# A change to a kernel

A Trainium2 kernel in Tile for eight cores. Each change is traced through the code before it is run; then its result is given, and at the end why.

## The inputs

From the reference program:

~~~python
kernel_name = 'mk_adaln_ffn_d1_seqx_r4_6d815f'
~~~

The reference program's inputs, by name, type and shape, before any split over the cores:

~~~text
x: bfloat16 [64, 64, 256]
cond_512: bfloat16 [64, 128]
L0_cond_down_project: bfloat16 [256, 64]
L0_cond_down_gamma: bfloat16 [128, 64]
L0_cond_down_beta: bfloat16 [128, 64]
L0_cond_up_project: bfloat16 [64, 256]
L0_cond_up_gamma: bfloat16 [128, 256]
L0_cond_up_beta: bfloat16 [128, 256]
L0_ffn_attn_norm_w: bfloat16 [256]
L0_ffn_ffn_norm_w: bfloat16 [256]
L0_ffn_qkv_w: bfloat16 [256, 1536]
L0_ffn_qkv_b: bfloat16 [1536]
L0_ffn_proj_w: bfloat16 [1024, 256]
L0_ffn_proj_b: bfloat16 [256]
L0_ffn_attn_sink: bfloat16 [16]
L0_ffn_gate_w: bfloat16 [256, 32]
L0_ffn_gate_b: bfloat16 [32]
L0_ffn_W_up: bfloat16 [32, 256, 512]
L0_ffn_W_down: bfloat16 [32, 256, 256]
~~~

## The kernel

This version passes the check below.

~~~python
import numpy as np
import concourse.bass as bass
from concourse import mybir
from concourse.libnrt import PhysicalAddress, get_dma_mask_from_physical, logical_to_physical_core_id
BF = mybir.dt.bfloat16
F16 = mybir.dt.float16
F32 = mybir.dt.float32
AF = mybir.ActivationFunctionType
ALU = mybir.AluOpType
AX = mybir.AxisListType
def input_shard_spec():
    ax = ("core_a", "core_b", "hbm")
    return {"x": (ax, None, None), "cond_512": (ax, None)}
def const_tables():
    pos = np.arange(64, dtype=np.float32) / 32.0
    inv = (1.0 / 150000.0 ** (np.arange(0, 64, 2, dtype=np.float32) / 64.0)).astype(np.float32)
    f = inv[:, None] * pos[None, :]
    cos = np.repeat(np.cos(f), 2, axis=0)
    sin = np.repeat(np.sin(f), 2, axis=0)
    cos = np.concatenate([cos, cos], 0)
    sin = np.concatenate([sin, sin], 0)
    rope = np.stack([cos, sin, cos / 8, sin / 8, sin / 8, -cos / 8], 1)
    ident = np.eye(128, dtype=np.float32)
    q = np.arange(128) % 64
    mask = np.where(np.arange(64)[None, :] > q[:, None], -1e30, 0.0).astype(np.float32)
    tri = (np.arange(128)[:, None] < np.arange(32)[None, :]).astype(np.float32)
    ev = np.arange(128, dtype=np.float32)[:, None]
    iota = np.broadcast_to(np.arange(128, dtype=np.float32)[None, :], (128, 128))
    return np.concatenate([ident, rope.reshape(128, 384), mask, tri, ev, iota], 1).astype(np.float32)
def bc(ap, axis, n):
    a = ap.unsqueeze(axis)
    shp = list(a.shape)
    shp[axis] = n
    return a.to_broadcast(shp)
def kernel(tc, ins, outs):
    nc = tc.nc
    E = 32
    x, cond = ins["x"], ins["cond_512"]
    L = {k[3:]: v for k, v in ins.items() if k.startswith("L0_")}
    import contextlib
    with contextlib.ExitStack() as st:
        wp = st.enter_context(tc.sbuf_pool(name="wp", bufs=1))
        bp = st.enter_context(tc.sbuf_pool(name="bp", bufs=1))
        sp = st.enter_context(tc.sbuf_pool(name="sp", bufs=2))
        pp = st.enter_context(tc.psum_pool(name="pp", bufs=3))
        cur = [0]
        nc.scalar.preload_act_table_set("natural_log_exp_and_others") if hasattr(nc.scalar, "preload_act_table_set") else nc.preload_act_table_set("natural_log_exp_and_others")
        def bank(dt=F32, shape=(128, 512), g=None):
            return pp.tile(list(shape), dt, name=f"bk{cur[0] if g is None else g}")
        def W(shape, dt, name):
            return wp.tile(list(shape), dt, name=name)
        ya = pp.tile([128, 4, 256], F32, name="ya", bufs=1)
        ones = W([128, 128], BF, "ones")
        nc.vector.memset(ones[:], 1.0)
        for _ in range(7):
            nc.tensor.matmul(ya[:, 0:2, :].rearrange("p i n -> p (i n)"), ones[:], bc(ones[:], 1, 4), start=True, stop=True, skip_group_check=True)
        x_sb = bp.tile([128, 4, 256], BF, name="x_sb")
        cond_sb = W([8, 128], BF, "cond_sb")
        ctab = W([128, 128], F32, "ctab")
        ctr = bp.tile([128, 609], F32, name="big")
        dgb = W([128, 2, 64], BF, "dgb")
        ugb = W([128, 2, 256], BF, "ugb")
        pd = W([128, 2, 64], BF, "pd")
        pu = W([128, 256], BF, "pu")
        wq = W([128, 2, 512], BF, "wq")
        wqs = bp.tile([128, 4096], BF, name="yT")
        wqv = wqs[:, 0:2048].rearrange("p (k n) -> p k n", k=2)
        qbv = W([1, 256], BF, "qbv")
        wo = W([128, 8, 256], BF, "wo")
        wg = W([128, 2, 32], BF, "wg")
        gb = W([1, 32], BF, "gb")
        wup = W([128, E, 2, 512], BF, "wup")
        wdn = W([128, E, 2, 256], BF, "wdn")
        tabs = nc.inline_tensor(const_tables(), name="ctabs")
        qkvb = L["ffn_qkv_b"]
        vr = W([24, 64], BF, "vr")
        nr = W([6, 128], BF, "nr")
        srow = W([1, 16], BF, "srow")
        nc.sync.dma_start(out=x_sb[:], in_=x[:, :, :].flatten().rearrange("(i p d) -> p i d", p=128, d=256))
        nc.scalar.dma_start(out=cond_sb[:], in_=cond[:, :])
        nc.sync.dma_start(out=ctab[:, 0:128], in_=tabs[:, 0:128])
        nc.sync.dma_start(out=ctr[:], in_=tabs[:, 128:737])
        nc.scalar.dma_start(out=dgb[:, 0, :], in_=L["cond_down_gamma"][:, :])
        nc.scalar.dma_start(out=dgb[:, 1, :], in_=L["cond_down_beta"][:, :])
        nc.scalar.dma_start(out=pd[:], in_=L["cond_down_project"][:, :].rearrange("(k p) h -> p k h", p=128))
        nc.sync.dma_start(out=ugb[:, 0, :], in_=L["cond_up_gamma"][:, :])
        nc.sync.dma_start(out=ugb[:, 1, :], in_=L["cond_up_beta"][:, :])
        nc.sync.dma_start(out=pu[0:64, :], in_=L["cond_up_project"][:, :])
        nc.sync.dma_start(out=pu[64:128, :], in_=L["cond_up_project"][:, :])
        nc.sync.dma_start(out=wqv, in_=L["ffn_qkv_w"][:, 0:1024].rearrange("(k p) n -> p k n", p=128))
        nc.sync.dma_start(out=wq[:], in_=L["ffn_qkv_w"][:, 1024:1536].rearrange("(k p) n -> p k n", p=128))
        nc.gpsimd.dma_start(out=nr[0:2, :], in_=L["ffn_attn_norm_w"][:].rearrange("(k p) -> k p", p=128))
        nc.gpsimd.dma_start(out=nr[2:4, :], in_=L["ffn_ffn_norm_w"][:].rearrange("(k p) -> k p", p=128))
        nc.gpsimd.dma_start(out=nr[4:6, :], in_=L["ffn_proj_b"][:].rearrange("(k p) -> k p", p=128))
        nc.gpsimd.dma_start(out=vr[:], in_=qkvb[:].rearrange("(r d) -> r d", d=64))
        nc.gpsimd.dma_start(out=srow[:], in_=L["ffn_attn_sink"][:].unsqueeze(0))
        nc.gpsimd.dma_start(out=qbv[:], in_=qkvb[1280:1536].unsqueeze(0))
        nc.gpsimd.dma_start(out=gb[:], in_=L["ffn_gate_b"][:].unsqueeze(0))
        wov = L["ffn_proj_w"][:, :].rearrange("(g h r d) n -> h d g r n", g=2, h=2, r=4)
        for hh in range(2):
            for g in range(2):
                nc.sync.dma_start(out=wo[hh * 64:hh * 64 + 64, g * 4:g * 4 + 4, :], in_=wov[hh][:, g])
        nc.sync.dma_start(out=wg[:], in_=L["ffn_gate_w"][:, :].rearrange("(k p) n -> p k n", p=128))
        for e in range(0, E, 4):
            nc.sync.dma_start(out=wup[:, e:e + 4].rearrange("p e k n -> p (e k) n"),
                              in_=L["ffn_W_up"][e:e + 4].rearrange("e (k p) n -> p (e k) n", p=128))
            nc.sync.dma_start(out=wdn[:, e:e + 4].rearrange("p e k n -> p (e k) n"),
                              in_=L["ffn_W_down"][e:e + 4].rearrange("e (k p) n -> p (e k) n", p=128))
        idb = W([128, 128], BF, "idb")
        idh = W([128, 128], F16, "idh")
        rope = W([128, 6, 64], F16, "rope")
        maskt = W([128, 64], BF, "maskt")
        nc.vector.tensor_copy(idb[:], ctab[:, 0:128])
        nc.gpsimd.tensor_copy(idh[:], ctab[:, 0:128])
        nc.gpsimd.tensor_copy(rope[:].rearrange("p a b -> p (a b)"), ctr[:, 0:384])
        nc.gpsimd.tensor_copy(maskt[:], ctr[:, 384:448])
        S0, S1, S2, N1, ST = 20, 17, 13, 76, 4
        SS = S1 + S2
        trib = W([32, 32], BF, "trib")
        nc.gpsimd.tensor_copy(trib[:], ctr[0:32, 448:480])
        iop = W([32, N1], F32, "iop")
        nc.gpsimd.tensor_scalar(iop[:], ctr[0:32, 481:481 + N1], 1.0, None, op0=ALU.add)
        evb = W([32, 1], BF, "evb")
        nc.gpsimd.tensor_copy(evb[:], ctr[0:32, 480:481])
        tvb = W([32, 4], BF, "tvb")
        for i in range(4):
            nc.gpsimd.memset(tvb[:, i:i + 1], float(i))
        onesf = W([128, 128], F32, "onesf")
        nc.vector.memset(onesf[:], 1.0)
        nhalf = W([128, 1], F32, "nhalf")
        nc.vector.memset(nhalf[:], -0.5)
        vrr = W([24, 64], BF, "vrr")
        v2_ = vr[:].rearrange("p (j t) -> p t j", t=2)
        r2_ = vrr[:].rearrange("p (j t) -> p t j", t=2)
        nc.gpsimd.tensor_scalar(r2_[:, 0], v2_[:, 1], -1.0, None, op0=ALU.mult)
        nc.gpsimd.tensor_copy(r2_[:, 1], v2_[:, 0])
        wkr = W([128, 2, 256], BF, "wkr")
        for k in range(2):
            src = wq[:, k, 0:256].rearrange("p (j t) -> p t j", t=2)
            dst = wkr[:, k, :].rearrange("p (j t) -> p t j", t=2)
            nc.gpsimd.tensor_scalar(dst[:, 0], src[:, 1], -1.0, None, op0=ALU.mult)
            nc.gpsimd.tensor_copy(dst[:, 1], src[:, 0])
        wqp = W([128, 2, 8, 128], BF, "wqp")
        condT = W([128, 8], BF, "condT")
        t = bank(BF, (128, 1024))
        nc.tensor.transpose(t[:, 0:8], cond_sb[:], idb[0:8, 0:8])
        nc.vector.tensor_copy(condT[:], t[:, 0:8])
        xT = W([128, 2, 512], BF, "xT")
        t = bank(BF, (128, 1024))
        for k in range(2):
            for i in range(4):
                nc.tensor.transpose(t[:, k * 512 + i * 128:k * 512 + i * 128 + 128], x_sb[:, i, k * 128:k * 128 + 128], idb[:])
        for k in range(2):
            nc.scalar.copy(xT[:, k, :], t[:, k * 512:k * 512 + 512])
        cdx = sp.tile([128, 8, 64], BF, name=f"ab{cur[0]}", bufs=2)
        nc.vector.tensor_copy(cdx[:], bc(condT[:], 2, 64))
        wd = sp.tile([128, 2, 8, 64], BF, name=f"pT{cur[0]}", bufs=1)
        dbb = sp.tile([128, 8, 64], BF, name=f"kt{cur[0]}", bufs=2)
        for hb in range(2):
            t = bank()
            t4 = t[:].rearrange("p (b two h) -> p b two h", b=4, two=2)
            for b in range(4):
                bb = hb * 4 + b
                nc.tensor.matmul(t[:, b * 128:b * 128 + 128], condT[:, bb:bb + 1].to_broadcast([128, 128]),
                                 dgb[:].rearrange("p a h -> p (a h)"), start=True, stop=True)
            nc.vector.tensor_tensor(wd[:, :, hb * 4:hb * 4 + 4, :], bc(pd[:], 2, 4), bc(t4[:, :, 0, :], 1, 2), op=ALU.mult)
            nc.scalar.copy(dbb[:, hb * 4:hb * 4 + 4, :], t4[:, :, 1, :])
        act = W([128, 4, 64], BF, "act")
        t = bank()
        for i in range(4):
            for par in range(2):
                b = 2 * i + par
                o = t[par * 64:par * 64 + 64, i * 64:i * 64 + 64]
                for n, lhs in enumerate([wd[:, 0, b, :], wd[:, 1, b, :], dbb[:, b, :], dbb[:, b, :]]):
                    nc.tensor.matmul(o, lhs, xT[:, n % 2, b * 64:b * 64 + 64], start=(n == 0), stop=(n == 3))
        nc.scalar.activation(act[:].rearrange("p i t -> p (i t)"), t[:, 0:256], AF.Relu)
        h0 = bp.tile([128, 2, 512], F32, name="h0")
        wu = sp.tile([128, 4, 256], BF, name="p20", bufs=1)
        ubb = sp.tile([128, 4, 256], BF, name="p21", bufs=1)
        for i in range(4):
            t = bank()
            nc.tensor.matmul(t[:], cdx[:, 2 * i:2 * i + 2, :].rearrange("p a h -> p (a h)"),
                             ugb[:].rearrange("p a h -> p (a h)"), start=True, stop=True)
            nc.vector.tensor_tensor(wu[:, i, :], pu[:], t[:, 0:256], op=ALU.mult)
            nc.scalar.copy(ubb[:, i, :], t[:, 256:512])
        for par in range(2):
            t = bank()
            t4 = t[:].rearrange("p (d i q) -> p d i q", d=2, i=4)
            ph = slice(par * 64, par * 64 + 64)
            for d in range(2):
                nc.tensor.matmul(t4[:, d], idb[:], xT[:, d, :].rearrange("p (i a q) -> p a i q", a=2, q=64)[:, par],
                                 start=(d == 0), stop=False, skip_group_check=True)
            for d in range(2):
                for i in range(4):
                    for lhs in (wu, ubb):
                        nc.tensor.matmul(t4[:, d, i, :], lhs[ph, i, d * 128:d * 128 + 128],
                                         act[ph, i, :], start=False, stop=True, skip_group_check=True)
            for d in range(2):
                o = h0[:, d, :].rearrange("p (i a q) -> p a i q", a=2, q=64)[:, par]
                if par == 0:
                    nc.scalar.copy(o, t4[:, d])
                else:
                    nc.vector.tensor_copy(o, t4[:, d])
        vec = W([128, 26], F32, "vec")
        t = bank(BF, (128, 1024))
        for hh in range(2):
            nc.tensor.transpose(t[hh * 64:hh * 64 + 64, 0:24], vr[:], idb[0:24, 0:24])
            nc.tensor.transpose(t[hh * 64:hh * 64 + 64, 24:48], vrr[:], idb[0:24, 0:24])
        nc.tensor.transpose(t[:, 48:54], nr[:], idb[0:6, 0:6])
        t2 = bank()
        for hh in range(2):
            nc.tensor.matmul(t2[hh * 64:hh * 64 + 64, 0:16], ones[0:1, 0:64], srow[:], start=True, stop=True)
        nc.tensor.matmul(t2[:, 16:48], ones[0:1, :], gb[:], start=True, stop=True)
        for hh in range(2):
            hs = slice(hh * 64, hh * 64 + 64)
            nc.vector.tensor_copy(vec[hs, 0:8].rearrange("p (g r) -> p g r", g=2),
                                  t[hs, 0:16].rearrange("p (g h r) -> p h g r", g=2, h=2)[:, hh])
            nc.vector.tensor_copy(vec[hs, 8:10], t[hs, 16 + hh:20:2])
            nc.vector.tensor_copy(vec[hs, 10:12], t[hs, 40 + hh:44:2])
            nc.vector.tensor_copy(vec[hs, 18:26].rearrange("p (g r) -> p g r", g=2),
                                  t2[hs, 0:16].rearrange("p (g h r) -> p h g r", g=2, h=2)[:, hh])
        nc.vector.tensor_copy(vec[:, 12:18], t[:, 48:54])
        gbb = W([128, 32], F32, "gbb")
        nc.vector.tensor_copy(gbb[:], t2[:, 16:48])
        qbf = vec[:, 0:8]
        kbf = [vec[:, 8:10], vec[:, 10:12]]
        nwf = vec[:, 12:16].rearrange("p (a k) -> p a k", a=2)
        pbf = vec[:, 16:18]
        sinkf = vec[:, 18:26]
        for k in range(2):
            for g in range(2):
                nc.vector.tensor_copy(wqp[:, k, g * 4:g * 4 + 4, :].rearrange("p r (h d) -> p r h d", h=2),
                                      wqv[:, k, g * 512:g * 512 + 512].rearrange("p (h r d) -> p r h d", h=2, r=4))
        wgs = W([128, 2, 32], F32, "wgs")
        for k in range(2):
            nc.gpsimd.tensor_scalar(wgs[:, k, :], wg[:, k, :], nwf[:, 1, k:k + 1], None, op0=ALU.mult)
        epsc = W([128, 1], F32, "epsc")
        nc.gpsimd.memset(epsc[:], 1e-5)
        rst = {}
        rtok = {}
        def rms_a(src, g, fast=True, tok=False, mid=None):
            cur[0] = g
            ts = slice(g * 256, g * 256 + 256)
            sq = sp.tile([128, 2, 256], BF, name=f"sq{g}", bufs=1)
            if False:
                nc.scalar.activation(sq[:], src[:, :, ts], AF.Square, scale=1.0 / 16)
            else:
                for k in range(2):
                    nc.scalar.activation(sq[:, k, :], src[:, k, ts], AF.Square, scale=1.0 / 16)
            t = bank()
            if fast:
                if tok:
                    for j in range(2):
                        for k in range(2):
                            nc.tensor.matmul(t[:, 256 + j:257 + j], sq[:, k, j * 128:j * 128 + 128], ones[:, 0:1], start=(k == 0), stop=(k == 1))
                    rs = rtok[g] = sp.tile([128, 2], F32, name=f"rs{g}", bufs=1)
                    nc.scalar.activation(rs[:], t[:, 256:258], AF.Ln, bias=epsc[:])
                    nc.scalar.activation(rs[:], rs[:], AF.Exp, scale=-0.5)
                    if mid:
                        mid()
                for k in range(2):
                    nc.tensor.matmul(t[:, 0:256], ones[:], sq[:, k, :], start=(k == 0), stop=(k == 1))
                rb = sp.tile([128, 256], F32, name=f"dg{g}", bufs=1)
                nc.scalar.activation(rb[:], t[:, 0:256], AF.Ln, bias=epsc[:])
                nc.scalar.activation(rb[:], rb[:], AF.Exp, scale=-0.5)
                rst[g] = rb
                return
            for j in range(2):
                for k in range(2):
                    nc.tensor.matmul(t[:, 256 + j:257 + j], sq[:, k, j * 128:j * 128 + 128], ones[:, 0:1], start=(k == 0), stop=(k == 1))
            rs = sp.tile([128, 2], F32, name=f"rs{g}", bufs=1)
            nc.vector.tensor_scalar(rs[:], t[:, 256:258], 1e-5, None, op0=ALU.add)
            nc.gpsimd.tensor_tensor(rs[:], rs[:], nhalf[:].to_broadcast([128, 2]), op=ALU.pow)
            rst[g] = rtok[g] = rs
        def rms_b(src, out, wsel, g, fast=True, eng=None, part=None):
            cur[0] = g
            ts = slice(g * 256, g * 256 + 256)
            if fast or part == 1:
                rb = rst[g]
            else:
                dg = sp.tile([128, 256], F32, name=f"dg{g}", bufs=1)
                for j in range(2):
                    nc.vector.tensor_scalar(dg[:, j * 128:j * 128 + 128], ctab[:, 0:128], rst[g][:, j:j + 1], None, op0=ALU.mult)
                rb = bank()
                for j in range(2):
                    nc.tensor.matmul(rb[:, j * 128:j * 128 + 128], onesf[:], dg[:, j * 128:j * 128 + 128], start=True, stop=True)
                rst[g] = rb
            if part == 0:
                return
            if eng is not None:
                for k in range(2):
                    eng.tensor_tensor(out[:, k, ts], xw[:, k, :], rb[:, 0:256], op=ALU.mult)
                return
            for k in range(2):
                nc.vector.scalar_tensor_tensor(out[:, k, ts], src[:, k, ts], nwf[:, wsel, k:k + 1], rb[:, 0:256], op0=ALU.mult, op1=ALU.mult)
        hT = bp.tile([128, 2, 512], F16, name="hT")
        h2 = bp.tile([128, 2, 512], F16, name="h2")
        v_sb = W([128, 4, 256], F16, "v_sb")
        kr = W([128, 2, 2, 512], F16, "kr")
        qr = bp.tile([128, 8, 2, 512], F16, name="big")
        yT = bp.tile([128, 4096], F16, name="yT")[:].rearrange("p (c t) -> p c t", c=8)
        x2 = h0
        kst, qst = {}, {}
        def k_mm(g, gp):
            cur[0] = g
            ts = slice(g * 256, g * 256 + 256)
            ab = sp.tile([128, 2, 256], F16, name=f"ab{g}", bufs=2)
            t = bank()
            for w in range(2):
                for k in range(2):
                    lhs = wq[:, k, gp * 128:gp * 128 + 128] if w == 0 else wkr[:, k, gp * 128:gp * 128 + 128]
                    nc.tensor.matmul(t[:, w * 256:w * 256 + 256], lhs, hT[:, k, ts], start=(k == 0), stop=(k == 1))
            for w in range(2):
                nc.scalar.activation(ab[:, w, :], t[:, w * 256:w * 256 + 256], AF.Identity, bias=kbf[w][:, gp:gp + 1])
            kst[g, gp] = ab
        def k_rope(g, gp):
            ts = slice(g * 256, g * 256 + 256)
            ab = kst[g, gp]
            for s in range(2):
                tt = sp.tile([128, 2, 256], F16, name=f"kt{g}", bufs=2)
                nc.vector.tensor_tensor(tt[:].rearrange("p w (b t) -> p w b t", b=4), ab[:].rearrange("p w (b t) -> p w b t", b=4),
                                        bc(rope[:, 2 + 2 * s:4 + 2 * s, :], 2, 4), op=ALU.mult)
                nc.vector.tensor_tensor(kr[:, gp, s, ts], tt[:, 0, :], tt[:, 1, :], op=ALU.add)
        def q_mm(g, c0):
            cur[0] = g
            ts = slice(g * 256, g * 256 + 256)
            t = bank()
            qa = qst[g, c0] = sp.tile([128, 2, 256], F16, name=f"qa{g}", bufs=2 + 2 * g)
            for c in (c0, c0 + 1):
                for k in range(2):
                    nc.tensor.matmul(t[:, (c - c0) * 256:(c - c0) * 256 + 256], wqp[:, k, c, :], hT[:, k, ts], start=(k == 0), stop=(k == 1))
            for c in (c0, c0 + 1):
                nc.scalar.activation(qa[:, c - c0, :], t[:, (c - c0) * 256:(c - c0) * 256 + 256], AF.Identity, bias=qbf[:, c:c + 1])
        def q_rope(g, c0):
            ts = slice(g * 256, g * 256 + 256)
            qa = qst[g, c0]
            for c in (c0, c0 + 1):
                nc.vector.tensor_tensor(qr[:, c, :, ts].rearrange("p s (b t) -> p s b t", b=4),
                                        bc(qa[:, c - c0, :].rearrange("p (b t) -> p b t", b=4), 1, 2),
                                        bc(rope[:, 0:2, :], 2, 4), op=ALU.mult)
        def vpart(g):
            cur[0] = g
            t = bank()
            for i in (2 * g, 2 * g + 1):
                o = t[:, (i % 2) * 256:(i % 2) * 256 + 256]
                for k in range(2):
                    nc.tensor.matmul(o, hT[:, k, i * 128:i * 128 + 128], wq[:, k, 256:512], start=(k == 0), stop=False)
                nc.tensor.matmul(o, ones[0:1, :], qbv[:], start=False, stop=True)
            nc.scalar.copy(v_sb[:, 2 * g:2 * g + 2, :], t[:].rearrange("p (i n) -> p i n", i=2))
        p2s = {}
        sst = {}
        def qk(b):
            cur[0] = b // 4
            if b % 2 == 0:
                p2s[b // 2] = sp.tile([128, 8, 2, 64], F16, name=f"p2{cur[0]}", bufs=1)
            S = bank(F32, (128, 8, 64))
            nc.tensor.matmul(S[:].rearrange("p c k -> p (c k)"), idb[:], bc(maskt[:], 1, 8), start=True, stop=False, skip_group_check=True)
            for c in range(8):
                for s in range(2):
                    for hh in range(2):
                        hs = slice(hh * 64, hh * 64 + 64)
                        nc.tensor.matmul(S[hs, c, :], qr[hs, c, s, b * 64:b * 64 + 64], kr[hs, c // 4, s, b * 64:b * 64 + 64],
                                         start=False, stop=True, skip_group_check=True)
            sst[b] = dict(S=S)
        def smax(*bs):
            for b in bs:
                cur[0] = b // 4
                mx = sst[b]["mx"] = sp.tile([128, 8], F32, name=f"mx{cur[0]}", bufs=3)
                nc.vector.tensor_reduce(mx[:], sst[b]["S"][:], axis=AX.X, op=ALU.max)
            for b in bs:
                cur[0] = b // 4
                mx = sst[b]["mx"]
                nc.vector.tensor_tensor(mx[:], mx[:], sinkf, op=ALU.max)
                es = sst[b]["es"] = sp.tile([128, 8], F32, name=f"es{cur[0]}", bufs=3)
                nc.gpsimd.tensor_tensor(es[:], sinkf, mx[:], op=ALU.subtract)
        def sexp(*bs):
            for b in bs:
                cur[0] = b // 4
                mx = sst[b]["mx"]
                dd = sp.tile([128, 512], F32, name=f"dd{cur[0]}", bufs=2)
                nc.vector.tensor_tensor(dd[:].rearrange("p (c k) -> p c k", c=8), sst[b]["S"][:], bc(mx[:], 2, 64), op=ALU.subtract)
                es = sst[b]["es"]
                pe = sst[b]["pe"] = sp.tile([128, 8, 64], F16, name=f"pe{cur[0]}", bufs=3 - cur[0])
                nc.scalar.activation(pe[:].rearrange("p c k -> p (c k)"), dd[:], AF.Exp)
                nc.scalar.activation(es[:], es[:], AF.Exp)
        def snorm(*bs, split=False):
            sms = []
            for b in bs:
                cur[0] = b // 4
                sm = sp.tile([128, 8], F32, name=f"sm{cur[0]}", bufs=2)
                nc.vector.tensor_reduce(sm[:], sst[b]["pe"][:], axis=AX.X, op=ALU.add)
                sms.append(sm)
            for b, sm in zip(bs, sms):
                nc.vector.tensor_tensor(sm[:], sm[:], sst[b]["es"][:], op=ALU.add)
            for b, sm in zip(bs, sms):
                nc.vector.reciprocal(sm[:], sm[:])
            for b, sm in zip(bs, sms):
                eng = nc.vector if split and b % 2 else nc.gpsimd
                eng.tensor_tensor(p2s[b // 2][:, :, b % 2, :], sst[b]["pe"][:], bc(sm[:], 2, 64), op=ALU.mult)
        pTs = {}
        def turnp(i):
            cur[0] = i // 2
            p2 = p2s[i]
            pT = pTs[i] = sp.tile([128, 8, 128], F16, name=f"pT{cur[0]}", bufs=1)
            t = bank(F16, (128, 1024))
            ts = (t, bank(F16, (128, 1024)) if i == 1 else t)
            for c in range(8):
                nc.tensor.transpose(ts[c // 4][:, c * 128:c * 128 + 128], p2[:, c].rearrange("p a k -> p (a k)"), idh[:])
            for gp in range(2):
                t = ts[gp]
                cp = nc.vector.tensor_copy if gp and i == 1 else nc.scalar.copy
                cp(pT[:, gp * 4:gp * 4 + 4].rearrange("p c t -> p (c t)"), t[:, gp * 512:gp * 512 + 512])
        def attend(i):
            cur[0] = i // 2
            pT = pTs[i]
            for par in range(2):
                yp = bank()
                y4 = yp[:].rearrange("p (g r q) -> p g r q", g=2, r=4)
                ps = slice(par * 64, par * 64 + 64)
                for gp in range(2):
                    for hh in range(2):
                        nc.tensor.matmul(y4[hh * 64:hh * 64 + 64, gp], v_sb[ps, i, (2 * gp + hh) * 64:(2 * gp + hh) * 64 + 64],
                                         pT[ps, gp * 4:gp * 4 + 4, hh * 64:hh * 64 + 64], start=True, stop=True, skip_group_check=True)
                b = 2 * i + par
                cp = nc.vector.tensor_copy if par and i == 1 else nc.scalar.copy
                cp(yT[:, :, b * 64:b * 64 + 64], yp[:].rearrange("p (c q) -> p c q", c=8))
        msk = W([128, 4, 32], BF, "msk")
        cw = W([128, 4, 32], BF, "cw")
        cT = W([32, 512], BF, "cT")
        acb = W([32, 4], BF, "acb")
        slot = W([32, 6], F32, "slot")
        sel0 = W([32, 2, S0], BF, "sel0")
        sel1 = W([32, 4, N1], BF, "sel1")
        CF = S0 + SS
        csel = W([128, CF + N1], F32, "csel")
        L1 = 2 * S0
        LF = L1 + 2 * SS
        LN = LF + 2 * N1
        lst = W([1, LN + 8], mybir.dt.int32, "lst")
        pst = {}
        def proj_mm(i, ds=(0, 1)):
            g = i // 2
            cur[0] = g
            if g not in pst:
                pst[g] = bank()
            t = pst[g]
            for d in ds:
                o = t[:, d * 256 + (i % 2) * 128:d * 256 + (i % 2) * 128 + 128]
                for c in range(8):
                    nc.tensor.matmul(o, wo[:, c, d * 128:d * 128 + 128], yT[:, c, i * 128:i * 128 + 128], start=(c == 0), stop=(c == 7))
        def proj_x2(g):
            ts = slice(g * 256, g * 256 + 256)
            t = pst[g]
            for d in range(2):
                nc.vector.scalar_tensor_tensor(x2[:, d, ts], t[:, d * 256:d * 256 + 256], pbf[:, d:d + 1], h0[:, d, ts], op0=ALU.add, op1=ALU.add)
        def residual(g):
            for i in (2 * g, 2 * g + 1):
                for d in range(2):
                    o = ya[:, i, d * 128:d * 128 + 128]
                    nc.tensor.matmul(o, x2[:, d, i * 128:i * 128 + 128], ctab[:, 0:128], start=(i % 2 == 0 and d == 0), stop=True, skip_group_check=True)
                    nc.tensor.matmul(o, xT[:, d, i * 128:i * 128 + 128], idb[:], start=False, stop=True, skip_group_check=True)
        gst = {}
        def gate_raw(g, js=(0, 1)):
            cur[0] = g
            if ("raw", g) not in gst:
                gst["raw", g] = bank()
            lg = gst["raw", g]
            for i in (2 * g + j for j in js):
                o = lg[:, (i % 2) * 32:(i % 2) * 32 + 32]
                for k in range(2):
                    nc.tensor.matmul(o, x2[:, k, i * 128:i * 128 + 128], wgs[:, k, :], start=(k == 0), stop=(k == 1))
        def gate_a(g, fill=None):
            cur[0] = g
            lg = gst["raw", g]
            lgs = sp.tile([128, 2, 32], F32, name=f"lgs{g}", bufs=1)
            m8 = sp.tile([128, 2, 8], F32, name=f"m8{g}", bufs=1)
            for j in range(2):
                nc.vector.scalar_tensor_tensor(lgs[:, j, :], lg[:, j * 32:j * 32 + 32], rtok[g][:, j:j + 1], gbb[:], op0=ALU.mult, op1=ALU.add)
            gi = slice(2 * g, 2 * g + 2)
            for j in range(2):
                nc.vector.max(m8[:, j, :], lgs[:, j, :])
            nc.vector.tensor_tensor(msk[:, gi, :], lgs[:], bc(m8[:, :, 3], 2, 32), op=ALU.is_ge)
            t = bank()
            for j in range(2):
                nc.tensor.matmul(t[0:32, j:j + 1], msk[:, 2 * g + j, :], ones[:, 0:1], start=True, stop=True)
            if fill:
                fill[0]()
            nc.vector.tensor_scalar(acb[:, gi], t[0:32, 0:2], 0.5, None, op0=ALU.is_ge)
            gd = sp.tile([128, 2, 32], F32, name=f"gd{g}", bufs=1)
            nc.vector.tensor_tensor(gd[:], lgs[:], bc(m8[:, :, 0], 2, 32), op=ALU.subtract)
            nc.scalar.activation(gd[:], gd[:], AF.Exp)
            gst[g] = gd
            if fill:
                fill[1]()
        def gate_b(g, fill=None):
            cur[0] = g
            gi = slice(2 * g, 2 * g + 2)
            rk = bank()
            a0, a1 = acb[:, 2 * g:2 * g + 1], acb[:, 2 * g + 1:2 * g + 2]
            nc.tensor.matmul(rk[0:32, 0:2], trib[:], acb[:, gi], start=True, stop=g == 1, skip_group_check=True)
            if g == 0:
                nc.tensor.matmul(rk[0:32, 1:2], ones[0:32, 0:32], a0, start=False, stop=True, skip_group_check=True)
                nc.tensor.matmul(rk[0:32, 2:3], ones[0:32, 0:32], a0, start=False, stop=True, skip_group_check=True)
                nc.tensor.matmul(rk[0:32, 2:3], ones[0:32, 0:32], a1, start=False, stop=True, skip_group_check=True)
                nc.vector.scalar_tensor_tensor(slot[:, 4:6], rk[0:32, 0:2], 1.0, acb[:, gi], op0=ALU.add, op1=ALU.mult)
                nc.vector.tensor_tensor(sel0[:], bc(iop[:, 0:S0], 1, 2), bc(slot[:, 4:6], 2, S0), op=ALU.is_equal)
                if fill:
                    fill()
                lists(sel0, [0, 1], 0, 0, S0)
                nc.vector.tensor_scalar(ov[:], rk[0:32, 2:3], -float(S0), 0.0, op0=ALU.add, op1=ALU.max)
                nc.gpsimd.tensor_scalar(slot[:, 0:2], slot[:, 4:6], -float(S0), None, op0=ALU.add)
                nc.gpsimd.tensor_scalar(ov[:], ov[:], 1.0, None, op0=ALU.add)
            else:
                nc.vector.scalar_tensor_tensor(slot[:, 2:3], rk[0:32, 0:1], ov[:], acb[:, 2:3], op0=ALU.add, op1=ALU.mult)
                nc.vector.scalar_tensor_tensor(slot[:, 3:4], rk[0:32, 1:2], 1.0, acb[:, 3:4], op0=ALU.add, op1=ALU.mult)
                nc.vector.tensor_tensor(sel1[:, 0:3, 0:S1], bc(iop[:, 0:S1], 1, 3), bc(slot[:, 0:3], 2, S1), op=ALU.is_equal)
                nc.vector.tensor_tensor(sel1[:, 3, 0:S2], iop[:, 0:S2], slot[:, 3:4].to_broadcast([32, S2]), op=ALU.is_equal)
                if fill:
                    fill()
                lists(sel1, range(3), L1, 0, S1, S2)
        def gate_c0(g):
            if ("gs", g) in gst:
                return
            gd = gst[g]
            nc.vector.tensor_tensor(gd[:], gd[:], msk[:, 2 * g:2 * g + 2, :], op=ALU.mult)
            gs = gst["gs", g] = sp.tile([128, 2], F32, name=f"gs{g}", bufs=1)
            nc.vector.tensor_reduce(gs[:], gd[:], axis=AX.X, op=ALU.add)
        def gate_c(g):
            cur[0] = g
            gi = slice(2 * g, 2 * g + 2)
            gd = gst[g]
            gate_c0(g)
            gs = gst["gs", g]
            nc.vector.reciprocal(gs[:], gs[:])
            nc.vector.tensor_tensor(cw[:, gi, :], gd[:], bc(gs[:], 2, 32), op=ALU.mult)
            t = bank(BF, (128, 1024))
            for j in range(2):
                nc.tensor.transpose(t[0:32, j * 128:j * 128 + 128], cw[:, 2 * g + j, :], idb[:])
            nc.vector.tensor_copy(cT[:, g * 256:g * 256 + 256], t[0:32, 0:256])
        def gate_d(g):
            cur[0] = g
            if g == 0:
                weights(sel0, [0, 1], 0, 0, S0)
            else:
                weights(sel1, range(3), S0, 0, S1, S2)
        ov = W([32, 1], F32, "ov")
        def lists(sel, tiles, base, lo, hi, more=0):
            m = hi - lo
            n = m + more
            t = bank()
            for q in range(2):
                for j, i in enumerate(tiles):
                    nc.tensor.matmul(t[0:1, q * n:q * n + m], evb[:] if q == 0 else tvb[:, i:i + 1], sel[:, i, lo:hi],
                                     start=(j == 0), stop=(j == len(tiles) - 1))
                if more:
                    nc.tensor.matmul(t[0:1, q * n + m:q * n + n], evb[:] if q == 0 else tvb[:, 3:4], sel[:, 3, 0:more], start=True, stop=True)
            nc.vector.tensor_copy(lst[:, base + 2 * lo:base + 2 * (lo + n)].rearrange("p (s q) -> p q s", q=2),
                                  t[0:1, 0:2 * n].rearrange("p (q s) -> p q s", q=2))
        def weights(sel, tiles, base, lo, hi, more=0):
            m = hi - lo
            n = m + more
            t = bank()
            for j, i in enumerate(tiles):
                nc.tensor.matmul(t[:, 0:m], cT[:, i * 128:i * 128 + 128], sel[:, i, lo:hi], start=(j == 0), stop=(j == len(tiles) - 1))
            if more:
                nc.tensor.matmul(t[:, m:n], cT[:, 384:512], sel[:, 3, 0:more], start=True, stop=True)
            if lo:
                nc.vector.tensor_copy(csel[:, base + lo:base + lo + n], t[:, 0:n])
            else:
                h = hi if base == 0 else ST
                nc.vector.tensor_scalar(csel[:, base:base + h], t[:, 0:h], 0.5, None, op0=ALU.mult)
                if h < n:
                    nc.vector.tensor_copy(csel[:, base + h:base + n], t[:, h:n])
        wupf = wup[:].rearrange("p e k n -> p e (k n)")
        wdnf = wdn[:].rearrange("p e k n -> p e (k n)")
        PE = mybir.EngineType.PE
        def mg():
            st_["r"] += 1
            return 0 if st_["s"] < S0 + 2 else st_["r"] % 2
        def up_mm(ve, vt):
            ug = bank(g=mg())
            for k in range(2):
                nc.tensor.matmul(ug[:], h2[:, k, bass.ds(vt * 128, 128)], wupf[:, bass.ds(ve, 1), k * 512:k * 512 + 512].rearrange("p a n -> p (a n)"),
                                 start=(k == 0), stop=(k == 1))
            return ug
        def up(ve, vt, ccol, use_tanh, ug=None):
            if ug is None:
                ug = up_mm(ve, vt)
            if use_tanh:
                tu = sp.tile([128, 512], F32, name="dd0", bufs=2)
                nc.scalar.activation(tu[:, 0:256], ug[:, 256:512], AF.Tanh, scale=0.5)
                if use_tanh == 1:
                    nc.scalar.activation(tu[:, 256:512], ug[:, 0:256], AF.Copy, scale=ccol)
                return ug, tu
            sg = sp.tile([128, 256], BF, name="sg", bufs=2)
            nc.scalar.activation(sg[:], ug[:, 256:512], AF.Silu)
            return ug, sg
        def mix(ug, sg, ccol, use_tanh):
            hm = sp.tile([128, 256], BF, name="hm", bufs=3)
            if use_tanh:
                nc.vector.scalar_tensor_tensor(sg[:, 0:256], sg[:, 0:256], 1.0, ug[:, 256:512], op0=ALU.add, op1=ALU.mult)
                if use_tanh == 1:
                    nc.gpsimd.tensor_tensor(hm[:], sg[:, 0:256], sg[:, 256:512], op=ALU.mult)
                else:
                    nc.vector.scalar_tensor_tensor(hm[:], ug[:, 0:256], ccol, sg[:, 0:256], op0=ALU.mult, op1=ALU.mult)
            else:
                nc.vector.scalar_tensor_tensor(hm[:], ug[:, 0:256], ccol, sg[:], op0=ALU.mult, op1=ALU.mult)
            return hm
        def turn(hm):
            tp = bank(BF, (128, 1024), g=mg())
            for f in range(2):
                nc.tensor.transpose(tp[:, f * 128:f * 128 + 128], hm[:, f * 128:f * 128 + 128], idb[:])
            hT_ = sp.tile([128, 256], BF, name="hmT", bufs=3)
            nc.scalar.copy(hT_[:], tp[:, 0:256])
            return hT_
        def down(ve, vt, hT_):
            for f in range(2):
                nc.tensor.matmul(ya[:, bass.ds(vt, 1), :].rearrange("p a n -> p (a n)"), hT_[:, f * 128:f * 128 + 128],
                                 wdnf[:, bass.ds(ve, 1), f * 256:f * 256 + 256].rearrange("p a n -> p (a n)"),
                                 start=False, stop=True, skip_group_check=True)
        def load(a, n):
            v = nc.values_load_multi_w_load_instructions(lst[0:1, a:a + 2 * n] if isinstance(a, int) else lst[0:1, bass.ds(a, 2 * n)], engines=(PE,), min_val=0, max_val=E - 1,
                                                         skip_runtime_bounds_check_because="an index by construction")[1]
            return [(v[2 * j], nc.s_assert_within(v[2 * j + 1], 0, 3, skip_runtime_bounds_check_because="an index by construction")) for j in range(n)]
        st_ = dict(vals=[], ug={}, hm={}, ht={}, s=0, r=0, pre={})
        NT = S0 + SS
        def form(j):
            return 0 if j >= S0 + ST else 1 if j < 9 else 2
        def moe(n):
            for _ in range(n):
                s = st_["s"]
                vals, ug, hm, ht = st_["vals"], st_["ug"], st_["hm"], st_["ht"]
                if s < S0 and s % 5 == 0 and s:
                    vals += load(2 * s, 5)
                elif S0 <= s < NT and (s - S0) % 6 == 0:
                    vals += load(L1 + 2 * (s - S0), 6)
                dp = lambda j: 3 if form(j) else 2
                for j in sorted(hm):
                    if j + dp(j) <= s:
                        ht[j] = turn(hm.pop(j))
                if s == S0 + ST:
                    nc.scalar.preload_act_table_set("silu_and_others") if hasattr(nc.scalar, "preload_act_table_set") else nc.preload_act_table_set("silu_and_others")
                if s < NT:
                    ug[s] = up(*vals[s], csel[:, s:s + 1], form(s), st_["pre"].pop(s, None))
                if 1 <= s < NT + 1:
                    hm[s - 1] = mix(*ug.pop(s - 1), csel[:, s - 1:s], form(s - 1))
                for j in sorted(ht):
                    if j + dp(j) + 1 <= s:
                        down(*vals[j], ht.pop(j))
                st_["s"] += 1
        def warm(n):
            for _ in range(n):
                nc.tensor.matmul(ya[:, 0:2, :].rearrange("p i n -> p (i n)"), idb[:], bc(idb[:], 1, 4), start=True, stop=True, skip_group_check=True)
        def fill(n):
            t = bank(g=1)
            for _ in range(n):
                nc.tensor.matmul(t[:], idb[:], bc(idb[:], 1, 4), start=True, stop=True, skip_group_check=True)
        order = st.enter_context(contextlib.ExitStack())
        order.enter_context(tc.manual_schedule())
        rms_a(h0, 0)
        warm(2)
        rms_b(h0, hT, 0, 0)
        k_mm(0, 0)
        q_mm(0, 0)
        k_mm(0, 1)
        q_mm(0, 2)
        k_rope(0, 0)
        q_rope(0, 0)
        rms_a(h0, 1)
        k_rope(0, 1)
        q_rope(0, 2)
        q_mm(0, 4)
        q_mm(0, 6)
        rms_b(h0, hT, 0, 1)
        q_rope(0, 4)
        q_rope(0, 6)
        vpart(0)
        warm(2)
        qk(0)
        qk(1)
        k_mm(1, 0)
        k_mm(1, 1)
        smax(0, 1)
        sexp(0, 1)
        qk(2)
        q_mm(1, 0)
        qk(3)
        smax(2, 3)
        q_mm(1, 2)
        q_mm(1, 4)
        snorm(0, 1)
        q_mm(1, 6)
        vpart(1)
        sexp(2, 3)
        warm(5)
        snorm(2, 3, split=True)
        turnp(0)
        k_rope(1, 0)
        warm(4)
        attend(0)
        warm(1)
        turnp(1)
        k_rope(1, 1)
        proj_mm(0, (0,))
        attend(1)
        q_rope(1, 0)
        q_rope(1, 2)
        proj_mm(0, (1,))
        proj_mm(1)
        proj_x2(0)
        gate_raw(0, (0,))
        xw = sp.tile([128, 2, 256], F32, name="pT0", bufs=1)
        for k in range(2):
            nc.gpsimd.tensor_scalar(xw[:, k, :], x2[:, k, 0:256], nwf[:, 1, k:k + 1], None, op0=ALU.mult)
        rms_a(x2, 0, tok=True, mid=lambda: gate_raw(0, (1,)))
        q_rope(1, 4)
        warm(3)
        gate_a(0)
        nc.scalar.preload_act_table_set("exp_and_others") if hasattr(nc.scalar, "preload_act_table_set") else nc.preload_act_table_set("exp_and_others")
        rms_b(x2, h2, 1, 0, eng=nc.gpsimd)
        gate_b(0, lambda: (warm(1), gate_c0(0)))
        warm(1)
        st_["vals"] += load(0, 1)
        st_["pre"][0] = up_mm(*st_["vals"][0])
        gate_c(0)
        st_["vals"] += load(2, 4)
        q_rope(1, 6)
        qk(4)
        gate_d(0)
        smax(4)
        moe(1)
        qk(5)
        sexp(4)
        moe(1)
        smax(5)
        qk(6)
        sexp(5)
        residual(0)
        moe(1)
        smax(6)
        snorm(4, 5, split=True)
        moe(1)
        qk(7)
        sexp(6)
        moe(1)
        smax(7)
        turnp(2)
        moe(1)
        sexp(7)
        attend(2)
        moe(1)
        snorm(6, 7, split=True)
        moe(1)
        proj_mm(2)
        moe(1)
        turnp(3)
        moe(1)
        attend(3)
        moe(2)
        proj_mm(3)
        proj_x2(1)
        gate_raw(1)
        rms_a(x2, 1, False)
        residual(1)
        moe(1)
        gate_a(1, (lambda: rms_b(x2, h2, 1, 1, False, part=0), lambda: rms_b(x2, h2, 1, 1, False, part=1)))
        fill(2)
        moe(1)
        gate_b(1, lambda: gate_c0(1))
        fill(1)
        moe(1)
        fill(1)
        gate_c(1)
        moe(1)
        gate_d(1)
        every = bp.tile([128, 7 * 1024], BF, name="big")
        parts = (every[:, 0:7 * 768].rearrange("p (r i d) -> p r i d", r=7, i=3), every[:, 7 * 768:7 * 1024].rearrange("p (r i d) -> p r i d", r=7, i=1))
        ob = bp.tile([128, 4, 256], BF, name="x_sb")
        out_v = outs[0][:, :, :].flatten().rearrange("(r i p d) -> p r i d", r=8, i=4, p=128)
        cc = st.enter_context(tc.collective(replica_groups=[list(range(8))], shared_outs=[every[:]], sems=2))
        def send(c, tiles):
            n = len(tiles)
            t0 = tiles[0]
            for arm in tc.SwitchCoreId([mybir.EngineType.Pool, mybir.EngineType.SP], n=128):
                r = arm.logical % 8
                root = arm.logical - r
                def phys(q):
                    return logical_to_physical_core_id(root + q, arm.node_id_4)
                def mask(q):
                    return get_dma_mask_from_physical(phys(q), phys(0))
                if r:
                    pa = PhysicalAddress.from_phys(phys(0), node_id=arm.node_id_4)
                    cc.remote_dma(parts[c][:, r - 1].rearrange("p i d -> p (i d)"), ob[:, t0:t0 + n, :].rearrange("p i d -> p (i d)"),
                                  remote_sem=cc.sems[c], pid=pa.pnc, routing_id=pa.rid, dma_engine_mask=mask(r))
                else:
                    if c == 0:
                        cc.wait_entry_barrier(synchronizes=[every[:]])
                    cc.wait_inc(cc.sems[c], sum(bin(mask(q)).count("1") for q in range(1, 8)), acquire=[parts[c]])
                    nc.sync.dma_start(out=out_v[:, 0, t0:t0 + n], in_=ob[:, t0:t0 + n, :])
                    for i in range(n):
                        nc.sync.dma_start(out=out_v[:, 1:8, t0 + i], in_=parts[c][:, :, i])
        def rest(count, first, tiles, cap):
            with tc.If(count > first):
                k = len(tiles)
                a = tiles[0]
                nc.vector.tensor_tensor(sel1[:, a:a + k, first:cap], bc(iop[:, first:cap], 1, k), bc(slot[:, a:a + k], 2, cap - first), op=ALU.is_equal)
                lists(sel1, tiles, LF, first, cap)
                weights(sel1, tiles, CF, first, cap)
                with tc.For_i(first, count, 1) as s:
                    ve, vt = load(s * 2 + LF, 1)[0]
                    c1 = csel[:, bass.ds(s + CF, 1)]
                    down(ve, vt, turn(mix(*up(ve, vt, c1, False), c1, False)))
        moe(2)
        t = bank()
        for i in range(3):
            nc.tensor.matmul(t[0:1, 0:1], acb[:, i:i + 1], ones[0:32, 0:1], start=(i == 0), stop=(i == 2))
        nc.tensor.matmul(t[0:1, 1:2], acb[:, 3:4], ones[0:32, 0:1], start=True, stop=True)
        nc.vector.tensor_scalar(lst[:, LN:LN + 1], t[0:1, 0:1], -float(S0), 0.0, op0=ALU.add, op1=ALU.max)
        nc.vector.tensor_copy(lst[:, LN + 1:LN + 2], t[0:1, 1:2])
        moe(1)
        n012, n3 = (nc.values_load(lst[0:1, LN + j:LN + j + 1], min_val=0, max_val=m, skip_runtime_bounds_check_because="a count of flags") for j, m in ((0, N1), (1, 32)))
        moe(S0 + S1 + 3 - st_["s"])
        rest(n012, S1, [0, 1, 2], N1)
        nc.vector.tensor_copy(ob[:, 0, :], ya[:, 0, :])
        moe(1)
        nc.vector.tensor_copy(ob[:, 1, :], ya[:, 1, :])
        moe(1)
        nc.vector.tensor_copy(ob[:, 2, :], ya[:, 2, :])
        send(0, [0, 1, 2])
        moe(NT + 3 - st_["s"])
        rest(n3, S2, [3], 32)
        nc.vector.tensor_copy(ob[:, 3, 0:128], ya[:, 3, 0:128])
        nc.scalar.copy(ob[:, 3, 128:256], ya[:, 3, 128:256])
        send(1, [3])
        order.close()
~~~

## The check

Each version is built for the chip and then run in the instruction-level simulator with its race detector on. The run must end, and the outputs must be finite and agree with the reference within bounds. A version can fail by a data race, a semaphore race, a deadlock, NaN or inf, wrong values, a read of memory that it has not written, or a refusal by the build. The simulator fills memory that was never written with NaN and refuses most reads of bytes that still belong to an earlier tile. Tile gives a tile its slot at its first write; tiles of one tag take their slots in the order in which the code first writes them, while other ready work may be reordered; a deadlock over slots is found when the kernel is built. The race detector takes semaphore waits and drains, with what follows from them, as order. Queue order serves between TensorE's matmuls and transposes, except in the row-tile case below; on another engine it does not order a compute instruction's write after an earlier compute instruction's read, whatever the distance. It also counts as data races, when nothing orders them, two engines on one PSUM bank and 32-partition quadrant, reads included; two matmuls from different row tiles of one tiling mode into one bank and quadrant; and two Pool instructions in which different Q7 cores both read or both write the same 16 partitions, the cores being counted from each operand's start partition. A wait on an engine's compute instruction covers its earlier compute instructions. Most reads of SBUF or PSUM bytes last written under another tensor's name are refused, padding included.

## Change 1, to the kernel above

~~~diff
--- before.py
+++ after.py
@@ -574,9 +574,13 @@
         wupf = wup[:].rearrange("p e k n -> p e (k n)")
         wdnf = wdn[:].rearrange("p e k n -> p e (k n)")
         PE = mybir.EngineType.PE
-        def mg():
+        def mg(k=0):
+            if st_["s"] < 12:
+                return 0
+            if st_["s"] < S0 + 2:
+                return k
             st_["r"] += 1
-            return 0 if st_["s"] < S0 + 2 else st_["r"] % 2
+            return st_["r"] % 2
         def up_mm(ve, vt):
             ug = bank(g=mg())
             for k in range(2):
@@ -607,7 +611,7 @@
                 nc.vector.scalar_tensor_tensor(hm[:], ug[:, 0:256], ccol, sg[:], op0=ALU.mult, op1=ALU.mult)
             return hm
         def turn(hm):
-            tp = bank(BF, (128, 1024), g=mg())
+            tp = bank(BF, (128, 1024), g=mg(1))
             for f in range(2):
                 nc.tensor.transpose(tp[:, f * 128:f * 128 + 128], hm[:, f * 128:f * 128 + 128], idb[:])
             hT_ = sp.tile([128, 256], BF, name="hmT", bufs=3)
@@ -810,14 +814,14 @@
                     ve, vt = load(s * 2 + LF, 1)[0]
                     c1 = csel[:, bass.ds(s + CF, 1)]
                     down(ve, vt, turn(mix(*up(ve, vt, c1, False), c1, False)))
-        moe(2)
+        moe(S0 + 1 - st_["s"])
         t = bank()
         for i in range(3):
             nc.tensor.matmul(t[0:1, 0:1], acb[:, i:i + 1], ones[0:32, 0:1], start=(i == 0), stop=(i == 2))
         nc.tensor.matmul(t[0:1, 1:2], acb[:, 3:4], ones[0:32, 0:1], start=True, stop=True)
         nc.vector.tensor_scalar(lst[:, LN:LN + 1], t[0:1, 0:1], -float(S0), 0.0, op0=ALU.add, op1=ALU.max)
         nc.vector.tensor_copy(lst[:, LN + 1:LN + 2], t[0:1, 1:2])
-        moe(1)
+        moe(3)
         n012, n3 = (nc.values_load(lst[0:1, LN + j:LN + j + 1], min_val=0, max_val=m, skip_runtime_bounds_check_because="a count of flags") for j, m in ((0, N1), (1, 32)))
         moe(S0 + S1 + 3 - st_["s"])
         rest(n012, S1, [0, 1, 2], N1)
~~~

### Trace

1. The diff, hunk by hunk.
 - `mg` gains `k=0`. It returns 0 while `st_["s"] < 12`, `k` for 12 to 21, and from 22 on increments `st_["r"]` and returns its parity. It selects PSUM tags `bk0` and `bk1`.
 - `turn` passes `mg(1)`, so its transpose bank goes to `bk1` for s = 12 to 21.
 - `moe(2)` becomes `moe(S0 + 1 - st_["s"])`, ahead of the count bank `t` (`bk1`) and the two writes of `lst[:, LN..LN+1]`.
 - `moe(1)` becomes `moe(3)`, ahead of the two `values_load` calls. This touches registers and `lst`.

2. Space. `pp` has `bufs=3` for the tags `bk0` and `bk1`, one 2 KiB bank each, and `ya` is [128,4,256] fp32, which is 4 KiB or two banks. 3 + 3 + 2 = 8 banks. No tag is added and the sizes are unchanged.

3. The value of `s` at each point. The `moe(1)` calls after `smax(4)`, `sexp(4)`, `residual(0)`, `snorm(4, 5)`, `sexp(6)`, `turnp(2)`, `attend(2)`, `snorm(6, 7)`, `proj_mm(2)` and `turnp(3)` give 10. `moe(2)` after `attend(3)` gives 12. The one after `residual(1)` runs s=12, the one after `fill(2)` s=13, the one after `gate_b(1)` s=14, and the one after `gate_c(1)` s=15. After `gate_d(1)` the counter is 16. The new call is `moe(21 - 16) = moe(5)`, s=16..20. `moe(3)` runs 21, 22, 23. Then `moe(S0 + S1 + 3 - 24) = moe(16)`, ending at 40 as before. All counts are positive and every index runs once.

4. Does the parity from s=22 differ from the old one? The old `mg` incremented on every call. Before s=22 it had made 22 calls for ups 0..21 (the first through `pre`) and 20 for turns j=0..19, since `form(j)` is 1 or 2 there and `dp` is 2. That is 42, even. The new counter is 0 at the same point, also even. So at s=22 the turn gets 1 and the up gets 0 in both versions, and the same tags follow to the end, `rest` included. Only the turns at s=12..21 change tag, which are j=10..19. This closes on the number 42.

5. Can `bk1` run out of slots, with PE waiting on a release that PE itself must feed? First the state before s=12. `proj_mm(2)` opens `pst[1]` in `bk1`, `turnp(3)` takes one bank and `attend(3)` two. Three slots with `pst[1]` held still suffice: the `turnp` bank is copied out by `scalar.copy` before `attend`'s second bank. The moe steps among them have s <= 11, where `mg` returns 0, so none of the new turns lands there. The limit 12 guards precisely this stretch.

6. First new trip, s=12. Since then, `proj_x2(1)` has read `pst[1]`. `gate_raw(1)` opened the `raw` bank, held until `gate_a`. `rms_a(x2, 1, False)` opened a bank that `nc.vector.tensor_scalar(rs[:], t[:, 256:258], ...)` reads at once. Live in program order at the turn of hm[10]: `raw` only, with the `rms_a` bank awaiting a vector read already issued. The turn takes a third slot at worst. `nc.scalar.copy(hT_[:], tp[:, 0:256])` empties it directly.

7. `gate_a(1)` comes next. `lg` is read into `lgs` before `t = bank()`. Then `msk` matmuls write `t`, and `fill[0]` opens `rb` through `rms_b(..., part=0)`. `t` is read by `acb`, and `rb` by part 1 in `fill[1]`. The turn bank of s=12 was read by a scalar copy issued earlier. Live at peak: `t` and `rb`, two of three. `fill(2)` takes one more bank with no reader, released by PE itself.

8. Middle trips, s=13, 14, 15. Before s=13 all of `rb`'s readers are already issued. Between 13 and 14, `gate_b(1)` opens `rk`, read by the two `slot` operations, then the `lists` bank, read by `tensor_copy(lst...)`; both are read before the next turn. `gate_c(1)` opens one bank, read into `cT`, and `gate_d(1)` one, read into `csel`. No `bk1` tile is held across a moe step, so each turn finds a slot whose releasing instruction precedes it in the code. No wait can point to later code.

9. Last trips, s=16..21. The turn uses `bk1` alone. The count bank `t` comes between s=20 and s=21 under `cur[0] = 1`, set by `gate_d(1)`, and its two readers follow at once. `bk0` holds at most the ups of s and s-1, because `mix` pops `ug[s - 1]` after `up(s)`. It has lost the turns, so its pressure falls. At s=22 and 23 the turn is `bk1` and the up `bk0`, so the switch is seamless.

10. Does a reused `bk1` bank mix row tiles without a wait? The new transposes take `hm`, 128 partitions, against a 128-wide identity. Earlier K=32 users (`rk`, `lists`, `weights`, the count) all have a vector reader before release. `gate_a`'s `msk` matmuls and `fill` use K=128, and `fill` has no reader, so PE queue order holds between it and a transpose. Two engines meeting in one bank would need a shared live tile, and the only reader of `tp` is the scalar copy, a tracked dependency.

11. Written bits and names. A transpose leaves bits in the bank it used; the Trainium skill (PSUM) says a 1- or 2-byte transpose overwrites and clears the bank's bits. Each later `bk1` matmul group opens with `start=True`, as `rk`, `lists`, `weights` and the count do; every reader of those takes only columns written under its own tile. The transposed range `tp[:, 0:256]` is fully written by f=0 and f=1.

12. The moved count. At s=20, `load(L1 + 0, 6)` reads `lst` 40..51. `lists(sel1, range(3), L1, 0, S1, S2)` wrote 40..99 in `gate_b(1)`. `csel` column 20 comes from `gate_d(1)`, and `h2` for tokens 256..511 from `gate_a(1)`. All precede s=20. The `LN` writes now come after that PE load. `LN` = 40 + 60 + 152 = 252, so the bytes are disjoint, and Tile orders any tile-level overlap anyway.

13. The count's readers. `acb` is complete since `gate_a(1)`. `values_load` follows both `LN` writes. The first use of `n012` is `rest(n012, S1, ...)` at s=40, after the load at s=24. Does register pressure on PE rise? The two count registers are now loaded later while the 12 of the s=20 load are live, and the old order held both sets from s=20. The lifetime shrinks.

14. Activation tables: `s == S0 + ST` is 24, now the first trip of `moe(16)`. Steps 21..23 have `form` 2, using Tanh under the earlier set. Nothing moves across the preload.

15. Weighing. The riskiest new access is the turn bank in `bk1` at s=12 beside the held `raw` bank. It closes on `nc.vector.tensor_scalar(rs[:], t[:, 256:258], ...)` having freed the `rms_a` bank and `proj_x2(1)` having freed `pst[1]`. The parity from s=22 is identical, and the moved count keeps every writer ahead of its reader. No fault was found; the forecast is a pass.

Verdict before the run: it passes the check (chance of passing: 94 in 100).

### Result

The version deadlocked.

~~~text
concourse.bass_interp.DeadlockException: Deadlock detected!
Tile bk1_2096 (needed by I-2094, BassTileConditionalBlock from kernel.py::807) is waiting for a slot of tag 'bk1' (without tag= or offset=, a tile's tag is its name) of pool 'pp' (bufs=3); only 1 of that tag's slots is held (by bk1_2085), but this control-flow block can't start until as many are free as its body uses.
If the tiles on a line above must be live at the same time, raise bufs= for their tag or give some of them another tag.
Core 0, ins I-2140, InstTensorCopy from kernel.py::828 deadlocked waiting for instruction I-2139, InstMatmult from kernel.py::622 to complete in instruction I-2140
Core 0, ins I-2140, InstTensorCopy from kernel.py::828 deadlocked waiting for instruction I-2094, BassTileConditionalBlock from kernel.py::807 to start in instruction I-2140
Core 0, ins I-2142, InstMatmult from kernel.py::616 deadlocked waiting for instruction I-2094, BassTileConditionalBlock from kernel.py::807 to start in instruction I-2142
Core 0, ins I-2142, InstMatmult from kernel.py::616 deadlocked waiting for instruction I-2127, InstMatmult from kernel.py::587 to start in instruction I-2142
Core 0, ins I-2143, InstMatmult from kernel.py::616 deadlocked waiting for instruction I-2142, InstMatmult from kernel.py::616 to start in instruction I-2143
Core 0, ins I-2143, InstMatmult from kernel.py::616 deadlocked waiting for instruction I-2127, InstMatmult from kernel.py::587 to start in instruction I-2143
Core 0, ins I-2145, InstTensorCopy from kernel.py::618 deadlocked waiting for instruction I-2143, InstMatmult from kernel.py::616 to complete in instruction I-2145
Core 0, ins I-2145, InstTensorCopy from kernel.py::618 deadlocked waiting for instruction I-2142, InstMatmult from kernel.py::616 to complete in instruction I-2145
Core 0, ins I-2145, InstTensorCopy from kernel.py::618 deadlocked waiting for instruction I-2094, BassTileConditionalBlock from kernel.py::807 to start in instruction I-2145
[cut]
~~~

## Trying a fix

The message says the `tc.If` of the first `rest` (line 807, block I-2094) needs more free `bk1` slots than two; `bk1_2085` holds the third. Counting back from the block over s=39, 2085 is `ug[39]`, whose `mix` at s=40 follows the block. The body takes three `bk1` banks: `lists`, `weights` and one of up or turn. Trace step 4 misreads `dp`: forms 1 and 2 give 3, form 0 gives 2. So 22 ups and 19 turns precede s=22, and the old counter was 41, odd. The change's early returns in `mg` leave it 0. From s=22 to 39 come 37 calls, so up 39 now draws 37, `bk1`, where it drew 78, `bk0`. A repair must restore odd parity at s=22; the initial value does this and keeps the moved turns. The second `rest` holds no `ug`. The message is cut.

~~~diff
--- before.py
+++ after.py
@@ -627,5 +627,5 @@
                                                          skip_runtime_bounds_check_because="an index by construction")[1]
             return [(v[2 * j], nc.s_assert_within(v[2 * j + 1], 0, 3, skip_runtime_bounds_check_because="an index by construction")) for j in range(n)]
-        st_ = dict(vals=[], ug={}, hm={}, ht={}, s=0, r=0, pre={})
+        st_ = dict(vals=[], ug={}, hm={}, ht={}, s=0, r=1, pre={})
         NT = S0 + SS
         def form(j):
~~~

With `r=1`, the 37 calls end at 38, so `ug[39]` lies in `bk0` and the block finds three free `bk1` slots; its own up takes `bk1` and its turn `bk0`, as in the passing kernel. Tags from s=22 equal the old ones. The remaining risk is the turns of s=12 to 21 in `bk1`: each has its scalar copy issued before the next bank, and the schedule had already got past them. The moved count keeps writers before readers. A pass is likely. Chance of passing: 90 in 100.

The patched version passed the check.

The run confirms that odd parity before s=22 lets the block start, with the turns of s=12 to 21 in `bk1` and the count moved; it tests neither hunk alone, and the patched version was not run on a chip. That a repair "must restore odd parity" is too strict: the block needs three free `bk1` slots, and any choice of tags that keeps `ug[39]` out of `bk1` gives it those. The patch cures the fault. It adds no order and gives up no part of the change, since the moved turns keep their tag. The code shows no other place to mend: nothing in `bk1` is held across the second `rest`.

## Why change 1 failed

A `tc.If` starts as a unit, and here, as the message says, it can't start until as many `bk1` slots are free as its body uses, so a `bk1` tile whose last reader stands after the block counts against it. Here the up tile crosses the block because `moe` runs `mix` one step later. In the passing kernel that tile lay in the other tag, thanks to `st_["r"] += 1` on every call, also where the returned tag was fixed at 0.

On a chip. The build stops while the instructions are being ordered, so no program exists and nothing reaches a chip.

The trace in hindsight. Step 4 went wrong. It says "`dp` is 2" for forms 1 and 2, but the code reads `dp = lambda j: 3 if form(j) else 2`. Its "j=10..19" should be j=9..18, and step 6's `hm[10]` is `hm[9]`. From the false 42 it concluded that the same tags follow, "`rest` included". Step 15 repeated the parity. Step 9 called the switch at s=22 "seamless" with the turn in `bk1` and the up in `bk0`; in the kernel before the change, and in the patched version, it is the other way round. Step 11's opening, that a transpose leaves bits, is wrong for these 2-byte transposes: by the page it cites they clear the bank's bits and set none on their outputs; its conclusion stands.

Step 8's "No wait can point to later code" was tested only between the moe steps up to s=15. No step summed the slots of the `tc.If` body in `rest` against tiles held across it. The printed `mix` at s-1, `moe(S0 + S1 + 3 - st_["s"])` and the body's banks would have shown it.

To carry over. When a change alters a counter that picks slot tags, recount its value on both versions up to each `tc.If`, then, for each tag, add the tiles still held across the block to all the slots its body takes, and compare the sum with `bufs`.
